# A change to a kernel

A Trainium2 kernel in Tile for eight cores. Each change is traced through the code before it is run; then its result is given, and at the end why.

## The inputs

From the reference program:

~~~python
kernel_name = 'mk_prb_d1_jaxref_r4_a6d52a'
~~~

The reference program's inputs, by name, type and shape, before any split over the cores:

~~~text
L0_attn_x: bfloat16 [1, 4096, 256]
L0_attn_Wq: bfloat16 [256, 256]
L0_attn_bq: bfloat16 [256]
L0_attn_Wk: bfloat16 [256, 256]
L0_attn_bk: bfloat16 [256]
L0_attn_Wv: bfloat16 [256, 256]
L0_attn_bv: bfloat16 [256]
L0_attn_Wo: bfloat16 [256, 256]
L0_attn_bo: bfloat16 [256]
L0_attn_gamma: bfloat16 [256]
L0_attn_beta: bfloat16 [256]
L0_attn_W1: bfloat16 [256, 1024]
L0_attn_b1: bfloat16 [1024]
L0_attn_W2: bfloat16 [1024, 256]
L0_attn_b2: bfloat16 [256]
L0_ffn_gate_w: bfloat16 [8, 256]
L0_ffn_gate_b: bfloat16 [8]
L0_ffn_up_w: bfloat16 [8, 816, 256]
L0_ffn_up_b: bfloat16 [8, 816]
L0_ffn_gp_w: bfloat16 [8, 816, 256]
L0_ffn_gp_b: bfloat16 [8, 816]
L0_ffn_down_w: bfloat16 [8, 256, 816]
L0_ffn_down_b: bfloat16 [8, 256]
~~~

## The kernel

This version passes the check below.

~~~python
import concourse.bass as bass
from concourse import mybir
from concourse.dve_ops import TENSOR_MUL_SAT, TENSOR_TENSOR_REDUCE_ADD_MIN
FP = mybir.dt.float32
BF = mybir.dt.bfloat16
I32 = mybir.dt.int32
I16 = mybir.dt.int16
U32 = mybir.dt.uint32
ACT = mybir.ActivationFunctionType
ALU = mybir.AluOpType
AX = mybir.AxisListType
ENG = mybir.EngineType
NEG = -1e30
BIG = 3.0e38
def input_shard_spec():
    return {}
def kernel(tc, ins, outs):
    nc = tc.nc
    x = ins["L0_attn_x"][0]
    out = outs[0][0]
    D, T, E, F, FF = 256, 512, 8, 816, 1024
    scale = 32.0 ** -0.5
    why = "the core index is in range(8)"
    with tc.sbuf_pool(name="const", bufs=1) as cp, \
         tc.sbuf_pool(name="work", bufs=2) as wp, \
         tc.psum_pool(name="psS", bufs=2) as psS, \
         tc.psum_pool(name="psA", bufs=2) as psA, \
         tc.psum_pool(name="psM", bufs=4) as psM:
        def ps(pool=psM):
            return pool.tile([128, 512], FP, name="mm", tag="mm")
        def psb(pool=psM):
            return pool.tile([128, 1024], BF, name="mmb", tag="mm")
        ident = cp.tile([128, 128], BF, name="ident")
        nc.gpsimd.memset(ident[:], 0.0)
        nc.gpsimd.affine_select(out=ident[:], in_=ident[:], compare_op=ALU.not_equal, fill=1.0,
                                base=0, pattern=[[-1, 128]], channel_multiplier=1)
        mhalf = cp.tile([128, 8], FP, name="mhalf")
        nc.gpsimd.memset(mhalf[:], -0.5)
        pid_s = nc.sync.partition_id()
        own = cp.tile([128, 4, D], BF, name="x_own")
        halo = cp.tile([128, D], BF, name="x_halo")
        lstart = nc.s_assert_within(pid_s * T - (pid_s > 0) * 64, 0, 4032, skip_runtime_bounds_check_because=why)
        rstart = nc.s_assert_within(pid_s * T + T - (pid_s > 6) * 64, 0, 4032, skip_runtime_bounds_check_because=why)
        nc.sync.dma_start(out=own[:], in_=x[bass.ds(pid_s * T, T), :].rearrange("(t p) d -> p t d", p=128))
        nc.sync.dma_start(out=halo[0:64, :], in_=x[bass.ds(lstart, 64), :])
        nc.sync.dma_start(out=halo[64:128, :], in_=x[bass.ds(rstart, 64), :])
        W = {}
        def load_w(n):
            W[n] = cp.tile([128, 2, D], BF, name=n)
            nc.sync.dma_start(out=W[n][:], in_=ins["L0_attn_" + n][:, :].rearrange("(k p) n -> p k n", p=128))
        for n in ("Wk", "Wq", "Wv"):
            load_w(n)
        w1 = cp.tile([128, 2, FF], BF, name="w1")
        w2 = cp.tile([128, 8, D], BF, name="w2")
        two = "(a b) -> a b"
        RQ, RK, RV, RGW, NA = 0, 2, 4, 6, 22
        rowa = cp.tile([NA, 128], BF, name="rowa")
        for at, n, src in ((RGW, 16, ins["L0_ffn_gate_w"][:, :].rearrange("e (k b) -> (e k) b", b=128)),
                           (RK, 2, ins["L0_attn_bk"][:].rearrange(two, b=128)),
                           (RQ, 2, ins["L0_attn_bq"][:].rearrange(two, b=128)),
                           (RV, 2, ins["L0_attn_bv"][:].rearrange(two, b=128))):
            nc.scalar.dma_start(out=rowa[at:at + n, :], in_=src)
        gbb = cp.tile([128, 1, E], BF, name="gbb")
        nc.scalar.dma_start(out=gbb[:, 0, :], in_=ins["L0_ffn_gate_b"][None, :].broadcast_to([128, E]))
        gT, uT, dT = [], [], []
        dL = cp.tile([128, E, D], BF, name="dL")
        for e in range(E):
            g = cp.tile([128, 2, F], BF, name=f"gT{e}")
            u = cp.tile([128, 2, F], BF, name=f"uT{e}")
            d = cp.tile([128, 6, D], BF, name=f"dT{e}")
            nc.sync.dma_start_transpose(out=g[:], in_=ins["L0_ffn_gp_w"][e])
            nc.sync.dma_start_transpose(out=u[:], in_=ins["L0_ffn_up_w"][e])
            if e == 0:
                load_w("Wo")
                nc.sync.dma_start_transpose(out=dL[:].rearrange("p e d -> p (e d)").rearrange("p (o n) -> p o n", o=1),
                                            in_=ins["L0_ffn_down_w"][:, :, 688:816].rearrange("e d f -> (e d) f"))
            nc.sync.dma_start_transpose(out=d[:], in_=ins["L0_ffn_down_w"][e][:, 0:768])
            gT.append(g); uT.append(u); dT.append(d)
            if e == 1:
                nc.sync.dma_start(out=w1[:], in_=ins["L0_attn_W1"][:, :].rearrange("(k p) n -> p k n", p=128))
                nc.sync.dma_start(out=w2[:], in_=ins["L0_attn_W2"][:, :].rearrange("(k p) n -> p k n", p=128))
        wq, wk, wv, wo = W["Wq"], W["Wk"], W["Wv"], W["Wo"]
        def down_w(e, m, k):
            return dT[e][:, m, k * 128:(k + 1) * 128] if m < 6 else dL[:, e, k * 128:(k + 1) * 128]
        ones = cp.tile([128, 128], BF, name="ones")
        nc.vector.memset(ones[:], 1.0)
        zero = cp.tile([128, 128], BF, name="zero")
        nc.vector.memset(zero[:], 0.0)
        tri = cp.tile([128, 128], BF, name="tri")
        nc.vector.memset(tri[:], 1.0)
        masks = cp.tile([128, 3, 256], BF, name="masks")
        nc.vector.memset(masks[:], 0.0)
        tab = cp.tile([128, 9, 64], BF, name="tab")
        nc.vector.memset(tab[:], 0.0)
        nc.vector.memset(tab[:, 0, :], NEG)
        nc.vector.memset(tab[:, 8, :], NEG)
        pid_v = nc.gpsimd.partition_id()
        for i in range(3):
            nc.gpsimd.affine_select(out=masks[:, i, :], in_=masks[:, i, :], compare_op=ALU.is_ge, fill=NEG,
                                    base=0, pattern=[[1, 256]], channel_multiplier=-1)
            nc.gpsimd.affine_select(out=masks[:, i, :], in_=masks[:, i, :], compare_op=ALU.is_ge, fill=NEG,
                                    base=128, pattern=[[-1, 256]], channel_multiplier=1)
            if i == 0:
                nc.gpsimd.tensor_tensor(out=masks[:, 0, 0:64], in0=masks[:, 0, 0:64],
                                        in1=tab[:, bass.ds(pid_v, 1), :], op=ALU.add)
        def ln_stats(src, n, nm):
            st = wp.tile([128, n, 6], FP, name="st" + nm)
            mv = wp.tile([128, n, 2], FP, name="mv" + nm)
            for i in range(n):
                nc.vector.bn_stats(out=st[:, i, :], in_=src(i))
            for i in range(n):
                nc.vector.bn_aggr(out=mv[:, i, :], in_=st[:, i, :])
            rs = wp.tile([128, n], FP, name="rs" + nm)
            nc.gpsimd.tensor_scalar(rs[:], mv[:, :, 1], 1e-5, None, ALU.add)
            nc.gpsimd.tensor_tensor(out=rs[:], in0=rs[:], in1=mhalf[:, 0:n], op=ALU.pow)
            return mv, rs
        with tc.high_priority():
            mv, rs = ln_stats(lambda i: own[:, i, :] if i < 4 else halo[:], 5, "1")
        xn = cp.tile([128, 5, D], BF, name="xn")
        for i in (4, 0, 1, 2, 3):
            src = own[:, i, :] if i < 4 else halo[:]
            nc.vector.tensor_scalar(xn[:, i, :], src, mv[:, i, 0:1], rs[:, i:i + 1], ALU.subtract, ALU.mult)
        nc.gpsimd.tensor_tensor(out=masks[:, 2, 192:256], in0=masks[:, 2, 192:256],
                                in1=tab[:, bass.ds(pid_v + 1, 1), :], op=ALU.add)
        nc.gpsimd.affine_select(out=tri[:], in_=tri[:], compare_op=ALU.is_ge, fill=0.0,
                                base=0, pattern=[[1, 128]], channel_multiplier=-1)
        iota8 = cp.tile([128, 1, E], FP, name="iota8")
        nc.gpsimd.iota(iota8[:], pattern=[[0, 1], [1, E]], base=0, channel_multiplier=0, allow_small_or_imprecise_dtypes=True)
        iotap = cp.tile([128, 1], FP, name="iotap")
        nc.gpsimd.iota(iotap[:], pattern=[[0, 1]], base=0, channel_multiplier=1, allow_small_or_imprecise_dtypes=True)
        iota = cp.tile([128, 1024], I16, name="iota")
        nc.gpsimd.iota(iota[:], pattern=[[1, 1024]], base=0, channel_multiplier=0)
        xT = cp.tile([128, 2, 512], BF, name="xT")
        for k in range(2):
            p = psb(psA)
            for t in range(4):
                nc.tensor.transpose(p[:, t * 128:(t + 1) * 128], own[:, t, k * 128:(k + 1) * 128], ident[:])
            nc.scalar.copy(xT[:, k, :], p[:, 0:512])
        cola = cp.tile([128, NA], FP, name="cola")
        colab = cp.tile([128, NA], BF, name="colab")
        p = psb(psA)
        nc.tensor.transpose(p[:, 0:NA], rowa[:], ident[0:NA, 0:NA])
        nc.vector.tensor_copy(cola[:], p[:, 0:NA])
        nc.vector.tensor_copy(colab[:], p[:, 0:NA])
        qb = cp.tile([128, 2], FP, name="qb")
        nc.vector.tensor_scalar(qb[:], cola[:, RQ:RQ + 2], scale, None, ALU.mult)
        gwT = colab[:, RGW:RGW + 16].rearrange("p (e k) -> p k e", k=2)
        pgate = ps(psA)
        for t in range(4):
            for k in range(2):
                nc.tensor.matmul(pgate[:, t * E:(t + 1) * E], xT[:, k, t * 128:(t + 1) * 128], gwT[:, k, :],
                                 start=k == 0, stop=k == 1)
        for k in range(2):
            nc.tensor.matmul(pgate[:, 32:40], ones[:], gwT[:, k, :], start=k == 0, stop=k == 1)
        xnT = cp.tile([128, 2, 640], BF, name="xnT")
        for k in range(2):
            p = psb()
            for t in range(4):
                nc.tensor.transpose(p[:, t * 128:(t + 1) * 128], xn[:, t, k * 128:(k + 1) * 128], ident[:])
            nc.tensor.transpose(p[:, 512:640], xn[:, 4, k * 128:(k + 1) * 128], ident[:])
            if k == 0:
                nc.vector.tensor_copy(xnT[:, k, 64:576], p[:, 0:512])
                nc.vector.tensor_copy(xnT[:, k, 0:64], p[:, 512:576])
                nc.vector.tensor_copy(xnT[:, k, 576:640], p[:, 576:640])
            else:
                nc.scalar.copy(xnT[:, k, 64:576], p[:, 0:512])
                nc.scalar.copy(xnT[:, k, 0:64], p[:, 512:576])
                nc.scalar.copy(xnT[:, k, 576:640], p[:, 576:640])
        qT = cp.tile([128, 2, 512], BF, name="qT")
        kT = cp.tile([128, 2, 640], BF, name="kT")
        for m in range(2):
            p = ps()
            for k in range(2):
                nc.tensor.matmul(p[:], wk[:, k, m * 128:(m + 1) * 128], xnT[:, k, 0:512], start=k == 0, stop=k == 1)
            nc.scalar.activation(kT[:, m, 0:512], p[:], ACT.Identity, bias=cola[:, RK + m:RK + m + 1])
            p = ps()
            for k in range(2):
                nc.tensor.matmul(p[:], wq[:, k, m * 128:(m + 1) * 128], xnT[:, k, 64:576], start=k == 0, stop=k == 1)
            nc.scalar.activation(qT[:, m, :], p[:], ACT.Identity, bias=qb[:, m:m + 1], scale=scale)
        v = cp.tile([128, 5, 8, 33], BF, name="v")
        nc.vector.memset(v[:, :, :, 32:33], 1.0)
        def late_keys():
            p = ps(psA)
            for m in range(2):
                for k in range(2):
                    nc.tensor.matmul(p[:, m * 128:(m + 1) * 128], wk[:, k, m * 128:(m + 1) * 128], xnT[:, k, 512:640],
                                     start=k == 0, stop=k == 1)
            for m in range(2):
                nc.scalar.activation(kT[:, m, 512:640], p[:, m * 128:(m + 1) * 128], ACT.Identity, bias=cola[:, RK + m:RK + m + 1])
        def values(j):
            p = ps(psA)
            for k in range(2):
                nc.tensor.matmul(p[:, 0:D], xnT[:, k, j * 128:(j + 1) * 128], wv[:, k, :], start=k == 0, stop=k == 1)
            nc.scalar.copy(v[:, j, :, 0:32], p[:, 0:D].rearrange("p (h d) -> p h d", h=8))
        lg = cp.tile([128, 4, E], FP, name="lg")
        G = cp.tile([128, 1, E], FP, name="G")
        nc.vector.tensor_copy(G[:, 0, :], pgate[:, 32:40])
        nc.vector.tensor_tensor(out=lg[:], in0=G[:].broadcast_to([128, 4, E]), in1=mv[:, 0:4, 0:1].broadcast_to([128, 4, E]), op=ALU.mult)
        nc.vector.tensor_tensor(out=lg[:], in0=pgate[:, 0:32].rearrange("p (t e) -> p t e", t=4), in1=lg[:], op=ALU.subtract)
        rs3 = rs[:].rearrange("p (t o) -> p t o", o=1)[:, 0:4, :]
        nc.vector.tensor_tensor(out=lg[:], in0=lg[:], in1=rs3.broadcast_to([128, 4, E]), op=ALU.mult)
        nc.vector.tensor_tensor(out=lg[:], in0=lg[:], in1=gbb[:].broadcast_to([128, 4, E]), op=ALU.add)
        top = cp.tile([128, 4, 8], FP, name="top")
        idx = cp.tile([128, 4, 8], U32, name="idx")
        for t in range(4):
            nc.vector.max(out=top[:, t, :], in_=lg[:, t, :])
        for t in range(4):
            nc.vector.max_index(idx[:, t, :], top[:, t, :], lg[:, t, :])
        idf = cp.tile([128, 4, 2], FP, name="idf")
        nc.vector.tensor_copy(idf[:], idx[:, :, 0:2])
        M = cp.tile([128, 2, 4, E], FP, name="M")
        L = cp.tile([128, 2, 4, E], FP, name="L")
        i8 = iota8[:].broadcast_to([128, 4, E])
        for r in range(2):
            ir = idf[:, :, r:r + 1].broadcast_to([128, 4, E])
            nc.vector.tensor_tensor(out=M[:, r], in0=i8, in1=ir, op=ALU.is_equal)
            nc.vector.tensor_tensor(out=L[:, r], in0=i8, in1=ir, op=ALU.is_gt)
        sel = cp.tile([128, 2, 4, E], BF, name="sel")
        nc.vector.tensor_tensor(out=sel[:, 0], in0=M[:, 0], in1=M[:, 1], op=ALU.add)
        nc.vector.tensor_tensor(out=sel[:, 1], in0=L[:, 0], in1=L[:, 1], op=ALU.add)
        p = ps(psA)
        pos_ps = p[:, 0:32].rearrange("p (t e) -> p t e", t=4)
        nc.tensor.matmul(p[:, 0:32], tri[:], sel[:, 0].rearrange("p t e -> p (t e)"), start=True, stop=False, skip_group_check=True)
        for s in range(1, 4):
            nc.tensor.matmul(p[:, s * E:32], ones[:], sel[:, 0, 0:4 - s].rearrange("p t e -> p (t e)"),
                             start=False, stop=s == 3, skip_group_check=True)
        p2 = ps(psA)
        for r in range(2):
            for t in range(4):
                nc.tensor.matmul(p2[:, r * E:(r + 1) * E], ones[:], sel[:, r, t, :], start=t == 0, stop=t == 3)
        cnt = cp.tile([128, 2, E], I32, name="cnt")
        nc.vector.tensor_scalar(cnt[:, 0, :], p2[:, 0:E], 1.0, None, ALU.max)
        nc.vector.tensor_copy(cnt[:, 1, :], p2[:, E:2 * E])
        pos = cp.tile([128, 4, E], FP, name="pos")
        posl = cp.tile([128, 4, E], FP, name="posl")
        nc.vector.tensor_copy(pos[:], pos_ps)
        nc.vector.tensor_tensor(out=posl[:], in0=pos[:], in1=sel[:, 0], op=ALU.mult)
        nc.vector.tensor_scalar(posl[:], posl[:], -1.0, None, ALU.add)
        offb = p2[:, E:2 * E].rearrange("p (o e) -> p o e", o=1).broadcast_to([128, 4, E])
        nc.vector.tensor_tensor(out=pos[:], in0=offb, in1=pos[:], op=ALU.add)
        RG, RB, R1, RD, RGP, NB = 0, 2, 4, 12, 28, 84
        rowb = cp.tile([NB, 128], BF, name="rowb")
        ubr = cp.tile([128, F], BF, name="ubr")
        nc.vector.memset(ubr[:], 0.0)
        gpb = ins["L0_ffn_gp_b"]
        nc.gpsimd.dma_start(out=ubr[0:E, :], in_=ins["L0_ffn_up_b"][:, :])
        for at, n, src in ((RGP, 48, gpb[:, 0:768].rearrange("e (m b) -> e m b", b=128)),
                           (RGP + 48, 8, gpb[:, 688:816]),
                           (RD, 16, ins["L0_ffn_down_b"][:, :].rearrange("e (k b) -> (e k) b", b=128)),
                           (R1, 8, ins["L0_attn_b1"][:].rearrange(two, b=128)),
                           (RG, 2, ins["L0_attn_gamma"][:].rearrange(two, b=128)),
                           (RB, 2, ins["L0_attn_beta"][:].rearrange(two, b=128))):
            nc.gpsimd.dma_start(out=rowb[at:at + n, :], in_=src)
        bc = cp.tile([128, 4, D], BF, name="bc")
        for i, n in ((3, "bo"), (1, "beta"), (2, "b2"), (0, "gamma")):
            nc.gpsimd.dma_start(out=bc[:, i, :], in_=ins["L0_attn_" + n][None, :].broadcast_to([128, D]))
        yT = []
        for e in range(2):
            yT.append(cp.tile([128, 2, 512], BF, name=f"yT{e}"))
            nc.vector.memset(yT[e][:], 0.0)
        yT = [yT[e % 2] for e in range(E)]
        colb = cp.tile([128, NB], FP, name="colb")
        p = psb(psA)
        nc.tensor.transpose(p[:, 0:NB], rowb[:], ident[0:NB, 0:NB])
        nc.vector.tensor_copy(colb[:], p[:, 0:NB])
        def col(r):
            return colb[:, r:r + 1]
        nc.vector.memset(dL[0:80, :, :], 0.0)
        hints = "an expert gets at most one slot per token"
        offs = {}
        def extents(e):
            offs[e] = nc.values_load(cnt[0:1, 1, e:e + 1], engines=[ENG.Pool], min_val=0, max_val=1024,
                                     skip_runtime_bounds_check_because=hints)
            for eng, et in ((nc.tensor, ENG.PE), (nc.scalar, ENG.Activation), (nc.vector, ENG.DVE)):
                n = nc.values_load(cnt[0:1, 0, e:e + 1], engines=[et], min_val=1, max_val=512,
                                   skip_runtime_bounds_check_because=hints)
                eng.move_shape([eng.shape_register(e)], [[(1, n)]])
                if et == ENG.PE:
                    eng.move_shape([eng.shape_register(8 + e)], [[(0, n)]])
                if et == ENG.Activation:
                    eng.move_shape([eng.shape_register(8 + e)], [[(1, n), (512, 7)]])
        def pe(ap, e):
            return ap.shape_from_register(nc.tensor.shape_register(e))
        def ac(ap, e):
            return ap.shape_from_register(nc.scalar.shape_register(e))
        def dv(ap, e):
            return ap.shape_from_register(nc.vector.shape_register(e))
        xres = cp.tile([128, 4, D], FP, name="xres")
        bow = cp.tile([128, 1, D], FP, name="bow")
        bowr = cp.tile([128, D], BF, name="bowr")
        nc.vector.memset(bowr[:], 0.0)
        pair = cp.tile([128, 128], BF, name="pair")
        nc.vector.memset(pair[:], 0.0)
        nc.vector.memset(pair[0:1, :], 1.0)
        nc.vector.memset(pair[32:33, :], 1.0)
        def residuals():
            p = ps(psA)
            for k in range(2):
                nc.tensor.matmul(p[:, 0:D], colab[:, RV + k:RV + k + 1].broadcast_to([128, 128]), wo[:, k, :], start=k == 0, stop=k == 1)
            nc.vector.tensor_tensor(out=bow[0:64, 0, :], in0=p[0:64, 0:D], in1=bc[0:64, 3, :], op=ALU.add)
            nc.vector.tensor_copy(bowr[0:1, :], bow[0:1, 0, :])
            nc.vector.tensor_copy(bowr[32:33, :], bow[32:33, 0, :])
            nc.vector.tensor_tensor(out=bowr[32:33, :], in0=bow[32:33, 0, :], in1=bowr[32:33, :], op=ALU.subtract)
            nc.gpsimd.tensor_tensor(out=bc[:, 2, :], in0=bc[:, 2, :], in1=bc[:, 1, :], op=ALU.add)
            for t in range(4):
                nc.gpsimd.tensor_tensor(out=xres[:, t, :], in0=own[:, t, :], in1=bc[:, 2, :], op=ALU.add)
        z = cp.tile([128, 4, D], BF, name="z")
        P, PT, oo, last = {}, {}, {}, {}
        def scores(t, g):
            mi = 0 if t == 0 else (2 if t == 3 else 1)
            if g == 0:
                P[t] = wp.tile([128, 8, 256], BF, name="P")
            mx = wp.tile([128, 2], FP, name="mx", bufs=4)
            S = psS.tile([128, 2, 256], FP, name="S")
            r = 32 * g
            for o in range(2):
                nc.tensor.matmul(S[:, o, :], qT[r:r + 32, o, t * 128:(t + 1) * 128],
                                 kT[r:r + 32, o, t * 128:t * 128 + 256], start=True, stop=True)
            for o in range(2):
                low = wp.tile([128, 256], FP, name="low", bufs=4)
                nc.vector.custom_op(TENSOR_TENSOR_REDUCE_ADD_MIN, out=low[:], in0=S[:, o, :], in1=masks[:, mi, :],
                                    s0=BIG, s1=-1.0, accum_out=mx[:, o:o + 1])
                last["exp"] = nc.scalar.activation(P[t][:, o * 4 + g, :], low[:], ACT.Exp, bias=mx[:, o:o + 1], scale=-1.0).ins
        def flip(t):
            PT[t] = wp.tile([128, 2, 8, 128], BF, name="PT")
            for kt in range(2):
                p = psb(psA)
                for h in range(8):
                    nc.tensor.transpose(p[:, h * 128:(h + 1) * 128], P[t][:, h, kt * 128:(kt + 1) * 128], ident[:])
                (nc.vector.tensor_copy if kt == 0 else nc.scalar.copy)(PT[t][:, kt, :, :], p[:].rearrange("p (h q) -> p h q", h=8))
        def pv(t):
            O = ps(psA)
            for h in range(8):
                for kt in range(2):
                    nc.tensor.matmul(O[:, h * 33:(h + 1) * 33], PT[t][:, kt, h, :], v[:, t + kt, h, :],
                                     start=kt == 0, stop=kt == 1)
            Ov = O[:, 0:264].rearrange("p (h d) -> p h d", h=8)
            rc = wp.tile([128, 8, 1], FP, name="rc")
            nc.vector.reciprocal(rc[:], Ov[:, :, 32:33])
            oo[t] = wp.tile([128, 8, 32], BF, name="o")
            nc.vector.tensor_tensor(out=oo[t][:], in0=Ov[:, :, 0:32], in1=rc[:].broadcast_to([128, 8, 32]), op=ALU.mult)
        oT = {}
        def turn(t):
            oT[t] = wp.tile([128, 2, 128], BF, name="oT")
            p = psb(psA)
            of = oo[t][:].rearrange("p h d -> p (h d)")
            for k in range(2):
                nc.tensor.transpose(p[:, k * 128:(k + 1) * 128], of[:, k * 128:(k + 1) * 128], ident[:])
            nc.vector.tensor_copy(oT[t][:], p[:, 0:256].rearrange("p (k q) -> p k q", k=2))
        def proj(t):
            p = ps(psA)
            nc.tensor.matmul(p[:, 0:D], ident[:], xn[:, t, :], start=True, stop=False)
            nc.tensor.matmul(p[:, 0:D], pair[:], bowr[:], start=False, stop=False)
            for k in range(2):
                nc.tensor.matmul(p[:, 0:D], oT[t][:, k, :], wo[:, k, :], start=False, stop=k == 1)
            held[t] = (p,) + ln_stats(lambda i: p[:, 0:D], 1, "2")
        held = {}
        def norm(t):
            p, mv2, rs2 = held.pop(t)
            nc.vector.tensor_scalar(z[:, t, :], p[:, 0:D], mv2[:, 0, 0:1], rs2[:, 0:1], ALU.subtract, ALU.mult)
            x1 = wp.tile([128, D], FP, name="x1", bufs=1)
            nc.gpsimd.tensor_tensor(out=x1[:], in0=z[:, t, :], in1=bc[:, 0, :], op=ALU.mult)
            nc.gpsimd.tensor_tensor(out=xres[:, t, :], in0=x1[:], in1=xres[:, t, :], op=ALU.add)
        x1T = cp.tile([128, 2, 512], BF, name="x1T", tag="xT")
        hT = cp.tile([128, 8, 512], BF, name="hT")
        def ffn_in(k):
            p = psb(psA)
            for t in range(4):
                nc.tensor.transpose(p[:, t * 128:(t + 1) * 128], z[:, t, k * 128:(k + 1) * 128], ident[:])
            nc.vector.tensor_scalar(x1T[:, k, :], p[:, 0:512], col(RG + k), col(RB + k), ALU.mult, ALU.add)
        def ffn_up(m):
            p = psS.tile([128, 512], FP, name="S")
            for k in range(2):
                nc.tensor.matmul(p[:], w1[:, k, m * 128:(m + 1) * 128], x1T[:, k, :], start=k == 0, stop=k == 1)
            with tc.issue_after(last["exp"]):
                last["gelu"] = nc.scalar.activation(hT[:, m, :], p[:], ACT.Gelu, bias=col(R1 + m)).ins
        def ffn_down(t):
            p = ps(psA)
            for k in range(8):
                nc.tensor.matmul(p[:, 0:D], hT[:, k, t * 128:(t + 1) * 128], w2[:, k, :], start=k == 0, stop=k == 7)
            nc.vector.tensor_tensor(out=xres[:, t, :], in0=p[:, 0:D], in1=xres[:, t, :], op=ALU.add)
        Yp = cp.tile([128, 2, 1536], BF, name="Yp")
        xg, hh = {}, {}
        Pe = {}
        def pick(e):
            extents(e)
            Pe[e] = wp.tile([128, 4, 512], BF, name="Pe")
            for t in range(4):
                nc.vector.tensor_scalar(dv(Pe[e][:, t, :], e), dv(iota[:, 0:512], e), posl[:, t, e:e + 1], None, ALU.is_equal)
        def gather(e):
            xg[e] = wp.tile([128, 2, 512], BF, name="xg")
            for k in range(2):
                p = ps()
                for t in range(4):
                    nc.tensor.matmul(pe(p[:], e), xn[:, t, k * 128:(k + 1) * 128], pe(Pe[e][:, t, :], e), start=t == 0, stop=t == 3)
                nc.scalar.activation(ac(xg[e][:, k, :], e), ac(p[:], e), ACT.Copy)
            hh[e] = wp.tile([128, 7, 512], BF, name="hh", bufs=3)
        gs = {}
        def gate(e, m):
            c0 = m * 128 if m < 6 else 688
            pg = ps()
            for k in range(2):
                nc.tensor.matmul(pe(pg[:], e), gT[e][:, k, c0:c0 + 128], pe(xg[e][:, k, :], e), start=k == 0, stop=k == 1)
            gs[e, m] = wp.tile([128, 512], BF, name="gs", bufs=3)
            nc.scalar.activation(ac(gs[e, m][:], e), ac(pg[:], e), ACT.Identity,
                                 bias=col(RGP + (e * 6 + m if m < 6 else 48 + e)))
        def glu(e, m):
            c0 = m * 128 if m < 6 else 688
            if m == 0:
                gate(e, 0)
            if m < 6:
                gate(e, m + 1)
            pu = ps()
            nc.tensor.matmul(pe(pu[:], e), ubr[:, c0:c0 + 128],
                             ident[:, e:e + 1].broadcast_to([128, 512]).shape_from_register(nc.tensor.shape_register(8 + e)),
                             start=True, stop=False)
            for k in range(2):
                nc.tensor.matmul(pe(pu[:], e), uT[e][:, k, c0:c0 + 128], pe(xg[e][:, k, :], e), start=False, stop=k == 1)
            nc.vector.custom_op(TENSOR_MUL_SAT, out=dv(hh[e][:, m, :], e), in0=dv(pu[:], e), in1=dv(gs[e, m][:], e), s0=BIG, s1=-BIG)
        def silu(e):
            with tc.issue_after(last["gelu"]):
                nc.scalar.activation(ac(hh[e][:], 8 + e), ac(hh[e][:], 8 + e), ACT.Silu)
        def down(e):
            for k in range(2):
                p = ps()
                for m in range(7):
                    nc.tensor.matmul(pe(p[:], e), down_w(e, m, k), pe(hh[e][:, m, :], e), start=m == 0, stop=m == 6)
                if k == 0:
                    nc.vector.tensor_scalar(dv(yT[e][:, k, :], e), dv(p[:], e), col(RD + 2 * e + k), None, ALU.add)
                else:
                    nc.scalar.activation(ac(yT[e][:, k, :], e), ac(p[:], e), ACT.Identity, bias=col(RD + 2 * e + k))
            nc.gpsimd.tensor_copy(Yp[:, :, bass.ds(offs[e], 512)], yT[e][:])
        meta = cp.tile([128, 2, 4, 3], BF, name="meta")
        gp = cp.tile([128, 2, 4], FP, name="gp")
        ms = cp.tile([128, 8, 4], FP, name="ms")
        C = []
        ex = cp.tile([128, 4, E], FP, name="ex")
        def soft():
            nc.vector.tensor_tensor(out=ex[:], in0=top[:], in1=top[:, :, 0:1].broadcast_to([128, 4, E]), op=ALU.subtract)
            nc.scalar.activation(ex[:], ex[:], ACT.Exp)
        def weights():
            Z = cp.tile([128, 4], FP, name="Z")
            nc.vector.tensor_reduce(out=Z[:], in_=ex[:], axis=AX.X, op=ALU.add)
            nc.vector.scalar_tensor_tensor(Z[:], Z[:], 1e-20, ex[:, :, 0], ALU.mult, ALU.add)
            nc.vector.tensor_tensor(out=Z[:], in0=Z[:], in1=ex[:, :, 1], op=ALU.add)
            nc.vector.reciprocal(Z[:], Z[:])
            for t in range(4):
                nc.vector.memset(meta[:, :, t, 0:1], 128.0 * t)
            for r in range(2):
                nc.vector.tensor_copy(meta[:, r, :, 1], iotap[:].broadcast_to([128, 4]))
                nc.vector.tensor_tensor(out=meta[:, r, :, 2], in0=ex[:, :, r], in1=Z[:], op=ALU.mult)
            for r in range(2):
                nc.vector.tensor_tensor(out=M[:, r], in0=M[:, r], in1=pos[:], op=ALU.mult)
                nc.vector.tensor_reduce(out=gp[:, r], in_=M[:, r], axis=AX.X, op=ALU.add)
            nc.vector.tensor_scalar(gp[:], gp[:], -1.0, None, ALU.add)
        pm = {}
        P2 = {}
        def mark(i):
            P2[i] = wp.tile([128, 1024], BF, name="P2", bufs=1)
            nc.vector.tensor_scalar(P2[i][:], iota[:], gp[:, i // 4, i % 4:i % 4 + 1], None, ALU.is_equal)
        def slots(i):
            if i == 0:
                pm[0] = ps(psA)
                nc.tensor.matmul(pm[0][:, 0:32], zero[:], ident[:, 0:32], start=True, stop=False, skip_group_check=True)
            for c in range(8):
                nc.tensor.matmul(pm[0][:, c * 4:c * 4 + 3], P2[i][:, c * 128:(c + 1) * 128], meta[:, i // 4, i % 4, :],
                                 start=False, stop=i == 7, skip_group_check=True)
            if i == 7:
                nc.vector.tensor_copy(ms[:, :, 0:3], pm[0][:, 0:32].rearrange("p (c f) -> p c f", c=8)[:, :, 0:3])
                nc.vector.tensor_tensor(out=ms[:, :, 3], in0=ms[:, :, 0], in1=ms[:, :, 1], op=ALU.add)
        def spread(c):
            if c % 4 == 0:
                C.append(wp.tile([128, 4, 512], BF, name="C", tag="P"))
            nc.vector.tensor_scalar(C[c // 4][:, c % 4, :], iota[:, 0:512], ms[:, c, 3:4], ms[:, c, 2:3], ALU.is_equal, ALU.mult)
        steps = {"S": scores, "T": flip, "V": pv, "O": turn, "W": proj, "Z": norm, "R": residuals, "X": soft, "Y": weights,
                 "q": values, "K": late_keys, "i": ffn_in, "f": ffn_up, "d": ffn_down, "p": pick, "G": gather, "m": glu,
                 "s": silu, "D": down, "k": mark, "l": slots, "c": spread}
        def run(a, b=""):
            a, b = a.split(), b.split()
            i = j = 0
            while i < len(a) or j < len(b):
                if j >= len(b) or (i < len(a) and i * len(b) <= j * len(a)):
                    w = a[i]
                    i += 1
                else:
                    w = b[j]
                    j += 1
                steps[w[0]](*[int(c) for c in w[1:]])
        with tc.manual_schedule(engines={ENG.PE, ENG.DVE}):
            run("S00 S01 q0 S02 q1 S03 p0 R X")
            run("S10 T0 S11 V0 q2 S12 O0 S13 W0 q3 S20 Z0",
                "G0 p1 m00 m01 m02 m03 G1 m04 m05 m06")
            run("T1 S21 V1 K S22 O1 S23 W1 q4 S30 Z1", "p2 m10 m11 m12 m13 m14 G2 m15 m16")
            run("T2 S31 V2 S32 O2 S33 W2 Y", "m20 m21 m22 m23")
            run("T3 Z2 V3 k0 O3 l0 W3 k1 Z3 l1", "p3 m24 m25 m26 G3")
            run("i0 i1 f0 f1 f2 f3 f4 f5 f6 f7", "k2 l2 k3 l3 k4 l4 k5 l5 k6 l6 k7 l7")
            run("s0 s1 D0 m30 s2 D1 m31 d0 p4 m32 D2 m33 d1 G4 m34 m35 m36")
            run("m40 s3 m41 m42 d2 D3 p5 m43 G5 m44 m45 d3 m46", "c0 c1 c2 c3")
            run("m50 s4 m51 m52 D4 p6 m53 G6 m54 m55 m56", "c4 c5 c6 c7")
            run("m60 s5 m61 m62 D5 p7 m63 G7 m64 m65 m66")
            run("m70 s6 m71 m72 D6 m73 m74 m75 m76 s7")
            run("D7")
        yn = [cp.tile([128, 4, D], BF, name="yna", tag="qT"), cp.tile([128, 4, D], BF, name="ynb", tag="z")]
        for h in range(2):
            p = psb()
            for c in range(4):
                for k in range(2):
                    nc.tensor.transpose(p[:, (c * 2 + k) * 128:(c * 2 + k + 1) * 128],
                                        Yp[:, k, (h * 4 + c) * 128:(h * 4 + c + 1) * 128], ident[:])
            pvw = p[:].rearrange("p (c d) -> p c d", c=4)
            if h == 0:
                nc.vector.tensor_copy(yn[0][:], pvw)
            else:
                nc.scalar.copy(yn[1][:], pvw)
        fin = cp.tile([128, 4, D], BF, name="fin", tag="kT")
        for t in range(4):
            p = ps()
            for c in range(8):
                nc.tensor.matmul(p[:, 0:D], C[c // 4][:, c % 4, t * 128:(t + 1) * 128], yn[c // 4][:, c % 4, :], start=c == 0, stop=c == 7)
            nc.vector.tensor_tensor(out=fin[:, t, :], in0=p[:, 0:D], in1=xres[:, t, :], op=ALU.add)
        every = [wp.tile([128, 8, D], BF, name=f"every{t}", tag="PT") for t in range(2)] + \
                [cp.tile([128, 8, D], BF, name=f"every{t}", tag=g) for t, g in ((2, "w1"), (3, "w2"))]
        ov = out[:, :].rearrange("(r t p) d -> t p r d", t=4, p=128)
        with tc.collective(replica_groups=[list(range(8))], shared_outs=[a[:] for a in every], sems=4) as cc:
            for t in range(4):
                cc.remote_dma_broadcast_einops(every[t][:], fin[:, t, :], remote_sem=cc.sems[t], repeat="R p f -> S p R f")
            for t in range(4):
                cc.wait_inc(cc.sems[t], 16, acquire=[every[t][:]])
                nc.sync.dma_start(out=ov[t], in_=every[t][:])
~~~

## The check

Each version is built for the chip and then run in the instruction-level simulator with its race detector on. The run must end, and the outputs must be finite and agree with the reference within bounds. A version can fail by a data race, a semaphore race, a deadlock, NaN or inf, wrong values, a read of memory that it has not written, or a refusal by the build. The simulator fills memory that was never written with NaN and refuses most reads of bytes that still belong to an earlier tile. Tile gives a tile its slot at its first write; tiles of one tag take their slots in the order in which the code first writes them, while other ready work may be reordered; a deadlock over slots is found when the kernel is built.

## Change 1, to the kernel above

~~~diff
--- before.py
+++ after.py
@@ -265,7 +265,8 @@
         nc.vector.tensor_copy(colb[:], p[:, 0:NB])
         def col(r):
             return colb[:, r:r + 1]
-        nc.vector.memset(dL[0:80, :, :], 0.0)
+        def trim():
+            nc.vector.memset(dL[0:80, :, :], 0.0)
         hints = "an expert gets at most one slot per token"
         offs = {}
         def extents(e):
@@ -372,7 +373,7 @@
             p = psS.tile([128, 512], FP, name="S")
             for k in range(2):
                 nc.tensor.matmul(p[:], w1[:, k, m * 128:(m + 1) * 128], x1T[:, k, :], start=k == 0, stop=k == 1)
-            with tc.issue_after(last["exp"]):
+            with tc.issue_after(last["silu"]):
                 last["gelu"] = nc.scalar.activation(hT[:, m, :], p[:], ACT.Gelu, bias=col(R1 + m)).ins
         def ffn_down(t):
             p = ps(psA)
@@ -418,8 +419,8 @@
                 nc.tensor.matmul(pe(pu[:], e), uT[e][:, k, c0:c0 + 128], pe(xg[e][:, k, :], e), start=False, stop=k == 1)
             nc.vector.custom_op(TENSOR_MUL_SAT, out=dv(hh[e][:, m, :], e), in0=dv(pu[:], e), in1=dv(gs[e, m][:], e), s0=BIG, s1=-BIG)
         def silu(e):
-            with tc.issue_after(last["gelu"]):
-                nc.scalar.activation(ac(hh[e][:], 8 + e), ac(hh[e][:], 8 + e), ACT.Silu)
+            with tc.issue_after(last["gelu"] if "gelu" in last else last["exp"]):
+                last["silu"] = nc.scalar.activation(ac(hh[e][:], 8 + e), ac(hh[e][:], 8 + e), ACT.Silu).ins
         def down(e):
             for k in range(2):
                 p = ps()
@@ -474,7 +475,7 @@
             nc.vector.tensor_scalar(C[c // 4][:, c % 4, :], iota[:, 0:512], ms[:, c, 3:4], ms[:, c, 2:3], ALU.is_equal, ALU.mult)
         steps = {"S": scores, "T": flip, "V": pv, "O": turn, "W": proj, "Z": norm, "R": residuals, "X": soft, "Y": weights,
                  "q": values, "K": late_keys, "i": ffn_in, "f": ffn_up, "d": ffn_down, "p": pick, "G": gather, "m": glu,
-                 "s": silu, "D": down, "k": mark, "l": slots, "c": spread}
+                 "s": silu, "D": down, "k": mark, "l": slots, "c": spread, "N": trim}
         def run(a, b=""):
             a, b = a.split(), b.split()
             i = j = 0
@@ -490,15 +491,14 @@
             run("S00 S01 q0 S02 q1 S03 p0 R X")
             run("S10 T0 S11 V0 q2 S12 O0 S13 W0 q3 S20 Z0",
                 "G0 p1 m00 m01 m02 m03 G1 m04 m05 m06")
-            run("T1 S21 V1 K S22 O1 S23 W1 q4 S30 Z1", "p2 m10 m11 m12 m13 m14 G2 m15 m16")
-            run("T2 S31 V2 S32 O2 S33 W2 Y", "m20 m21 m22 m23")
-            run("T3 Z2 V3 k0 O3 l0 W3 k1 Z3 l1", "p3 m24 m25 m26 G3")
-            run("i0 i1 f0 f1 f2 f3 f4 f5 f6 f7", "k2 l2 k3 l3 k4 l4 k5 l5 k6 l6 k7 l7")
-            run("s0 s1 D0 m30 s2 D1 m31 d0 p4 m32 D2 m33 d1 G4 m34 m35 m36")
-            run("m40 s3 m41 m42 d2 D3 p5 m43 G5 m44 m45 d3 m46", "c0 c1 c2 c3")
-            run("m50 s4 m51 m52 D4 p6 m53 G6 m54 m55 m56", "c4 c5 c6 c7")
-            run("m60 s5 m61 m62 D5 p7 m63 G7 m64 m65 m66")
-            run("m70 s6 m71 m72 D6 m73 m74 m75 m76 s7")
+            run("T1 S21 V1 K S22 O1 S23 W1 q4 S30 Z1", "N p2 m10 m11 m12 m13 m14 G2 m15 m16")
+            run("T2 S31 V2 S32 O2 S33 W2", "m20 m21 m22 m23")
+            run("s0 s1 T3 Z2 p3 V3 D0 O3 D1 Y W3 Z3", "m24 m25 m26 s2 G3 m30 m31")
+            run("i0 D2 k0 i1 f0 f1 f2 l0 k1 f3 f4 f5 l1 k2 f6 f7", "m32 m33 p4 m34 G4 m35 m36 m40 m41")
+            run("s3 m42 l2 k3 d0 D3 m43 l3 k4 p5 d1 m44 l4 k5 G5 m45 d2 m46 l5 k6")
+            run("m50 s4 m51 d3 l6 k7 m52 D4 p6 l7 m53 G6 m54 c0 m55 m56 c1")
+            run("m60 s5 m61 m62 D5 p7 m63 G7 m64 m65 m66", "c2 c3 c4")
+            run("m70 s6 m71 m72 D6 m73 m74 m75 m76 s7", "c5 c6 c7")
             run("D7")
         yn = [cp.tile([128, 4, D], BF, name="yna", tag="qT"), cp.tile([128, 4, D], BF, name="ynb", tag="z")]
         for h in range(2):
~~~

### Trace

1. The hunks, in order.
   - `dL[0:80]` zeroing becomes a function `trim`, no longer run at its old place.
   - `ffn_up` orders its Gelu after `last["silu"]` instead of `last["exp"]`.
   - `silu` orders after `last["gelu"]` if present, else `last["exp"]`, and records `last["silu"]`.
   - `steps` gains `"N": trim`.
   - The `run` lists are rewritten: N is added; Y moves later; s0, s1, D0, D1, s2 and D2 move before or among i/f; k/l spread over three lists; c moves later. Tags touched: psA, psM and psS slots, `hh`, `xg`, `Pe`, `gs`, `P2`, `P`/`C`.

2. `trim`. Writer of `dL`: the transposing DMA over `down_w[:, :, 688:816]`. Columns 688..767 are already covered by `dT`, so rows 0..79 must be zeroed before the first read, which is `down_w(e, 6, k)` in D0. N is first in the second list of the T1 line. That list has 10 items against 11, so the merge runs T1, N, S21, p2, V1, m10, K, m11, and so on. N is traced after the DMA and two lists before D0, so the chain is DMA, memset, matmul. The DMA does not depend on DVE, hence no cycle. Partitions 0..79 start at 0, and the operand is as it was. The zeroing still precedes every read.

3. The `last` dictionary. Is `last["silu"]` defined when f0 runs? s0, s1 and s2 are all in the third rewritten list, and f0 is in the fourth. It is defined. s0, s1, s2 find no "gelu" and take `last["exp"]`, set by S33 in the list before. f0..f7 all take s2. s3, at the head of the next list, takes f7's Gelu. The `.ins` value is the same kind stored for exp and gelu. The edges run exp → s0..s2 → f0..f7 → s3.., always forward in program order.

4. Merge of the third list, 12 against 7, rule `i * 7 <= j * 12`: s0 m24 s1 m25 T3 Z2 m26 p3 V3 s2 D0 G3 O3 D1 m30 Y W3 m31 Z3. s2 follows m26, which is the last write of `hh[2]`. D0 follows s0; D1 follows s1. G3 follows p3, and m30 follows G3. V3 follows T3, O3 follows V3, W3 follows O3, Z3 follows W3.

5. `hh` with bufs=3. `hh[3]` is first written at m30 and needs `hh[0]`, whose last reader is D0, earlier in that order. `hh[4]` at m40 needs `hh[1]`, released by D1. `hh[5]` at m50 needs D2 (fourth list). `hh[6]` at m60 needs D3, in the s3 list. `hh[7]` at m70 needs D4, in the m50 list. Each release is ahead of the claim on PE.

6. Merge of the fourth list, 16 against 9: i0 m32 D2 m33 k0 i1 p4 f0 f1 m34 f2 l0 G4 k1 m35 f3 f4 m36 f5 l1 m40 k2 f6 m41 f7. i0 reads `z` for t 0..3, and Z3 ended the prior list. m40 follows G4. f0 follows i0 and i1, so both halves of `x1T` exist.

7. `xg` and `Pe`, two slots each. G3 replaces `xg[1]`, last read in m16; G4 replaces `xg[2]`, last read in m26; G5 replaces `xg[3]`, read until m36; G6 replaces `xg[4]`, read until m46; G7 replaces `xg[5]`, read until m56. All earlier. p3 replaces `Pe[1]` after G1, p4 replaces `Pe[2]` after G2, p5 comes after G3, p6 after G4, p7 after G5. `gs` never has two experts open, since each m sequence finishes before the next starts; at most the pair m and m+1 is live out of 3.

8. `P2`, one slot. Sequence: k0 l0 k1 l1 k2 | l2 k3 l3 k4 l4 k5 l5 k6 | l6 k7 l7. Every k(i+1) follows l(i), so the DVE rewrite waits only on PE work already placed ahead. Y, which writes `gp` and `meta`, precedes k0.

9. psA, two slots. At T3 the bank of W2 is held until Z2. T3 kt=0 takes the other bank and is drained by a DVE copy that sits before Z2 in DVE order; kt=1 then takes that bank and ScalarE drains it. Does anything in between need both? No: Z2 then releases W2's bank, and V3 comes after. V3, O3, W3 are single banks drained in order. From l0 to l7 `pm[0]` holds one bank. What claims psA in that span? Only d0, d1, d2, d3 (i0 and i1 precede l0), each one bank drained by its own DVE add before the next. T, V, W all lie before l0. No claim needs two.

10. Does the long open accumulation in `pm[0]` suffer from other `first_mm` matmuls? The Trainium skill's PSUM page says a `first_mm` clears bits only in its own 2 KiB bank, and `pm[0]` keeps its bank to itself until l7. The opening matmul of `zero` sets the bits for columns 0..31, and later ones add. The sum is unchanged.

11. psS: `ffn_up` banks are drained by Gelu, which is ordered after s2. s2 needs the `hh[2]` writes through m26 and, by its `issue_after` edge, the last Exp, all on earlier PE, DVE and ScalarE work, so f2 on PE cannot be waiting on something behind itself. psM: `pg` is drained by ScalarE, `pu` by DVE, `down` by both. D2 k=0 writes `yT[0]`, which waits for Pool's copy of D0; that copy needs `offs[0]`, loaded at p0. No loop.

12. `Yp` windows overlap, so later experts must overwrite the tails of earlier ones. D order is D0, D1, D2, D3, D4, D5, D6, D7, still ascending, and the copies overlap on one tile through tracked dependencies. `offs[e]` is set at p(e), always before D(e). Shape registers e and 8+e are distinct per expert.

13. Remaining lists. s3 list: s3 follows m36; d0 follows f7, so `hT` is complete; D3 follows s3; p5 precedes G5. m50 list: s4 follows m46, D4 follows s4, l7 precedes c0, and `ms` is written at l7. Then c0 c1 | c2 c3 c4 | c5 c6 c7, with `C` appended at c0 and c4 in order; tag P slots were released by T2 and T3 long before. s5, s6, s7 follow m56, m66, m76. d3 precedes the final add with `xres`. All eight of each k, l, f, c, all four d, and every m, s, D occur once.

14. Weighing. No new operand or size appears, so no space or legality question arises. The riskiest access is `hh[3]` at m30 reusing the slot of `hh[0]`, closed by D0 placed before m30 in the merged order; next is psA with `pm[0]` held across d0..d3, closed by the single-bank use of `ffn_down`. No fault was found, and the forecast is that the version passes.

Verdict before the run: it passes the check (chance of passing: 92 in 100).

### Result

The version passed the check.

## Why change 1 passed

A near version read memory that it had not written, or went out of bounds:

~~~text
concourse.bass_interp.WorkerFailure: Worker process crashed during simulation: 1 (exit code 1), 2 (exit code 1), 3 (exit code 1), 4 (exit code 1), 5 (exit code 1), 6 (exit code 1), 7 (exit code 1), 8 (exit code 1)
Worker 1 raised RuntimeError: Attempt to read data for sbuf tensor ms_413 (id: 90) accessed memory that's uninitialized
(The other workers' errors are in this exception's `raised`, and on stderr.)
~~~

From that version to this one:

~~~diff
--- before.py
+++ after.py
@@ -497,5 +497,5 @@
             run("i0 D2 k0 i1 f0 f1 f2 l0 k1 f3 f4 f5 l1 k2 f6 f7", "m32 m33 p4 m34 G4 m35 m36 m40 m41")
             run("s3 m42 l2 k3 d0 D3 m43 l3 k4 p5 d1 m44 l4 k5 G5 m45 d2 m46 l5 k6")
-            run("m50 s4 m51 d3 l6 k7 m52 D4 p6 m53 l7 G6 m54 m55 m56", "c0 c1")
+            run("m50 s4 m51 d3 l6 k7 m52 D4 p6 l7 m53 G6 m54 c0 m55 m56 c1")
             run("m60 s5 m61 m62 D5 p7 m63 G7 m64 m65 m66", "c2 c3 c4")
             run("m70 s6 m71 m72 D6 m73 m74 m75 m76 s7", "c5 c6 c7")
~~~

The easiest break is `spread`, which reads `ms[:, c, 3:4]` and `ms[:, c, 2:3]`. `ms` has no earlier write: it is filled only in `slots` under `if i == 7`, so l7 must be traced before c0. Nothing else in the code supplies those bytes.

The near version ran `"m50 s4 m51 d3 l6 k7 m52 D4 p6 m53 l7 G6 m54 m55 m56"` beside `"c0 c1"`. `run` takes from the first list while `i * len(b) <= j * len(a)`. With lengths 15 and 2 it takes m50, then 1 * 2 <= 0 fails and c0 comes second. The next test, j = 1, holds up to i = 7, so seven more first-list items pass and c1 follows D4, still ahead of l7. Both therefore read `ms` before its writer, and Tile had no earlier write to order them behind. The message names it: "sbuf tensor ms_413" is "uninitialized". It does not name the instruction; c0 is the likely reader.

The passing version folds c0 and c1 into the one list, `p6 l7 m53 G6 m54 c0 m55 m56 c1`. With `b` empty, the list runs as written and l7 precedes c0. The deciding rule, the merge condition, comes from the code.

On a chip. No chip run of this version is shown, and a pass in the simulator leaves that open.

The trace in hindsight. The forecast was right. Step 13 decided it: "l7 precedes c0, and `ms` is written at l7", which is exactly the order the near version lost. Step 14 ranked `hh[3]` and psA as riskier and did not name that read among its top risks, though both were closed soundly. The merges of steps 2, 4 and 6 recount correctly: 11 against 10, 12 against 7, 16 against 9. The pass settles, for the simulator, the slot doubts of steps 5, 7, 8 and 9 and the ordering edges of steps 3 and 11.

To carry over. When step lists that a proportional merge interleaves are re-cut, run the merge rule by hand: a second list's first item lands right after the first item of the other, so a reader whose only writer sits late in that other list can be traced before it.
